# A change to a kernel

A Trainium2 kernel in raw Bass. Each change is traced through the code before it is run; then its result is given, and at the end why.

## The inputs

From the reference program:

~~~python
kernel_name = 'mk_adaln_ffn_d1_seqx_r4_936328'
_drawn_inputs = setup_inputs
def setup_inputs(seed: int=0):
    np.random.seed(seed)
    _w = jnp.asarray
    def _rec_inputs():
        import jax
        import jax.numpy as jnp
        _rk = jax.random.key(seed)
        x = -1.394e-06 + 0.9999 * jax.random.normal(jax.random.fold_in(_rk, 1), (16, 256, 512), jnp.float32)
        _lenS = 256 - jax.random.randint(jax.random.fold_in(_rk, 7), (16,), 0, max(1, 256 // 4) + 1, jnp.int32)
        _lenS2 = 256 - jax.random.randint(jax.random.fold_in(_rk, 8), (16,), 0, max(1, 256 // 4) + 1, jnp.int32)
        cond_2048 = -0.00499425 + 1.0058 * jax.random.normal(jax.random.fold_in(_rk, 11), (16, 512), jnp.float32)
        return (x, cond_2048)
    x, cond_2048 = _rec_inputs()
    def _L0_cond_setup():
        import jax, jax.numpy as jnp
        import numpy as np
        B, T, D = (16, 128, 512)
        key = jax.random.key(seed)
        k0, k1, k2, k3 = jax.random.split(key, 4)
        scale = 1.0 / np.sqrt(D)
        return {'initial_state': jax.random.normal(k0, (B, D), jnp.float32), 'inputs': jax.random.normal(k1, (B, T, D), jnp.float32), 'W_ih': jax.random.normal(k2, (D, 3 * D), jnp.float32) * scale, 'W_hh': jax.random.normal(k3, (D, 3 * D), jnp.float32) * scale, 'b_ih': jnp.zeros((3 * D,), jnp.float32), 'b_hh': jnp.zeros((3 * D,), jnp.float32)}
    _L0_cond_all = _L0_cond_setup()
    _L0_cond_in = {k: v for k, v in _L0_cond_all.items() if k in ('W_ih', 'W_hh', 'b_ih', 'b_hh')}
    del _L0_cond_all
    def _L0_ffn_setup():
        import jax, jax.numpy as jnp
        import numpy as np
        TOP_K = 2
        key = jax.random.key(seed)
        ks = jax.random.split(key, 5)
        B, T, D, E, H = (4, 512, 512, 8, 352)
        s = 1.0 / np.sqrt(D)
        sh = 1.0 / np.sqrt(H)
        return {'x': jax.random.normal(ks[0], (B, T, D), dtype=jnp.float32), 'Wg': jax.random.normal(ks[1], (E, D), dtype=jnp.float32) * s, 'W1': jax.random.normal(ks[2], (E, H, D), dtype=jnp.float32) * s, 'W2': jax.random.normal(ks[3], (E, H, D), dtype=jnp.float32) * s, 'W3': jax.random.normal(ks[4], (E, D, H), dtype=jnp.float32) * sh}
    _L0_ffn_all = _L0_ffn_setup()
    _L0_ffn_in = {k: v for k, v in _L0_ffn_all.items() if k in ('Wg', 'W1', 'W2', 'W3')}
    del _L0_ffn_all
    return {'x': x, 'cond_2048': cond_2048, 'L0_cond_W_ih': _L0_cond_in['W_ih'], 'L0_cond_W_hh': _L0_cond_in['W_hh'], 'L0_cond_b_ih': _L0_cond_in['b_ih'], 'L0_cond_b_hh': _L0_cond_in['b_hh'], 'L0_ffn_Wg': _L0_ffn_in['Wg'], 'L0_ffn_W1': _L0_ffn_in['W1'], 'L0_ffn_W2': _L0_ffn_in['W2'], 'L0_ffn_W3': _L0_ffn_in['W3']}
def setup_inputs(seed=0):
    import zlib
    import numpy as np
    out = dict(_drawn_inputs(seed))
    spreads = {'L0_cond_b_ih': (0.0, 0.1), 'L0_cond_b_hh': (0.0, 0.323)}
    factors = {'cond_2048': 3.616}
    for name, (base, spread) in spreads.items():
        noise = np.random.default_rng([zlib.crc32(name.encode()), seed]).standard_normal(out[name].shape)
        drawn = base * np.exp(spread * noise) if base else spread * noise
        out[name] = jnp.asarray(drawn.astype(out[name].dtype))
    for name, factor in factors.items():
        out[name] = (out[name] * factor).astype(out[name].dtype)
    return out
~~~

## The kernel

This version passes the check below. Parts that the changes do not touch are left out, as marked.

~~~python
from contextlib import ExitStack
import concourse.bass as bass
from concourse import mybir
F32 = mybir.dt.float32
F32R = mybir.dt.float32r
F16 = mybir.dt.float16
I32 = mybir.dt.int32
U32 = mybir.dt.uint32
ALU = mybir.AluOpType
ACT = mybir.ActivationFunctionType
AX_X = mybir.AxisListType.X
RMAX = bass.bass_isa.ReduceOp.max
P = 128
def gru_moe_kernel(nc, x_feat, x_tok, h0_feat, w_hh, b_feat, w_gate, w_units, w_inproj, out):
    CHUNKS, _, K, CHUNK_TOK = x_feat.shape
    B = h0_feat.shape[2]
    D = K * P
    M = 3 * K
    E = w_gate.shape[2]
    UNITS = w_units.shape[0]
    HE = UNITS * P // E
    WI = w_inproj.shape[0]
    MW = M // WI
    NTOK = CHUNKS * CHUNK_TOK
    T = NTOK // B
    BS = 4
    BTOK = BS * B
    UNITS_X = NTOK // P
    GS = P // B
    GROUPS = NTOK // P
    CAP = NTOK
    SLOTS = CAP // P
    DUMMY = E * SLOTS
    TILES = (2 * NTOK + E * (P - 1)) // P
    FULL = -((E * (P - 1) - 2 * NTOK) // P)
    NOBODY = 1 << 20
# ... lines 37 to 51 stand in the diff
        return (j + 7) // 2 if j < FULL else GROUPS
    BLOCKS = T // BS
    BATCH = M // 2
    def batch_at(t):
# ... lines 56 to 66 stand in the diff
        if (t + 1 - FIRST) % CYCLE == 0 and t + 1 >= FIRST:
            work += [("X", (t + 1 - FIRST) // CYCLE)]
        return work
    main = [b for t in range(T) for b in blocks(t)]
    LAST = GROUPS - 1
    tail = [("R1", LAST)]
    for j in range(MAIN_TILES, TILES + 2):
# ... lines 74 to 80 stand in the diff
            tail += [("B", j)]
        if j == MAIN_TILES:
            tail += [("R2", LAST)]
        if j - 1 < TILES:
            tail += [("T", j - 1)]
    TR_NO = {b: n for n, b in enumerate([b for b in main + tail if b[0] in ("T", "R1")
                                              or b[0] == "X" and b[1] <= MAIN_TILES])}
# ... lines 88 to 90 left out
    for b in main + tail:
# ... lines 92 to 117 left out
    with ExitStack() as ctx:
        def sb(name, shape, dt=F32):
            return ctx.enter_context(nc.sbuf_tensor(name, shape, dt))
        def ps(name, shape, dt=F32):
            return ctx.enter_context(nc.psum_tensor(name, shape, dt))
        def sem(name):
            return ctx.enter_context(nc.semaphore(name))
        ident = sb("ident", [P, P], F16)
        earlier = sb("earlier", [P, P], F16)
        ones = sb("ones", [P, P], F16)
# ... lines 128 to 137 left out
        mags = sb("mags", [P, 12])
# ... lines 139 to 156 left out
        xgt = sb("xgt", [P, 4 * D], F16)
# ... lines 158 to 163 left out
        WORK = 4 * D
        work = sb("work", [P, WORK // 4 + 2 * HE + HB * P])
# ... lines 166 to 190 left out
        top = sb("top", [P, 8])
# ... lines 192 to 200 left out
        pos_i = sb("pos_i", [P, 2], I32)
# ... lines 202 to 210 left out
        fold = sb("fold", [P, E])
        taken = sb("taken", [P, 1])
        next_v = sb("next_v", [P, E])
# ... lines 214 to 220 stand in the diff
        tsc = sb("tsc", [P, 4, 4])
        wi_sum = sb("wi_sum", [P, WI])
        wi_max_sb = sb("wi_max_sb", [P, WI])
        wi_pw = sb("wi_pw", [P, WI])
# ... lines 225 to 230 stand in the diff
        h_tok = nc.dram_tensor("h_tok", [NTOK, 2 * D], F16, kind="Internal").ap()
        meta = nc.dram_tensor("meta", [(DUMMY + 1) * P, 2], F32, kind="Internal").ap()
        gr_ps = ps("gr_ps", [P, K, 2, B])
# ... lines 234 to 238 left out
        gi_ps = ps("gi_ps", [P, 512])
        y_ps = ps("y_ps", [P, 512])
        tr_ps = ps("tr_ps", [P, 1024], F16)
        BATCH_BANKS = (gi_ps, b_ps)
        def route_ps(g):
            return a_ps if g < LAST else gi_ps
        small_loaded = sem("small_loaded")
# ... lines 246 to 252 stand in the diff
        consts = sem("consts")
        setup = sem("setup")
        whh_mag = sem("whh_mag")
        mags_summed = sem("mags_summed")
        max_ready = sem("max_ready")
        wi_mag = sem("wi_mag")
        wi_max = sem("wi_max")
        wi_scaled = sem("wi_scaled")
        wi_hi = sem("wi_hi")
# ... lines 262 to 272 stand in the diff
        gi_mm = sem("gi_mm")
        gi_taken = sem("gi_taken")
        gates_open = sem("gates_open")
# ... lines 276 to 313 left out
        def h_parts(t):
            g, s = divmod(t, GS)
            return hlog[:, g % 2, :, :, s * B:(s + 1) * B]
        def raw_in(e, w):
            if e == E - 1:
                return (place(7, RAW3, RAW3 + RAW2), place(7, 0, RAW2), work[:, 0:HB * D])[w]
            return place(RAW_SLOT[e], *((0, RAW2), (RAW2, RAW3), (RAW3, SLOT))[w])
        def split_out(e, w, i):
            at, size = ((UP1, UP2 // 2), (UP2, UP2 // 2), (UP3, HB * D))[w]
            return wexp[:, e, at + i * size:at + (i + 1) * size]
        def weights(e, w, i):
            at, size = ((UP1, UP2 // 2), (UP2, UP2 // 2), (UP3, HB * D))[w]
            return wexp[:, bass.ds(e, 1), at + i * size:at + (i + 1) * size]
# ... lines 327 to 333 stand in the diff
        def _(sp):
            def load_x(u):
                if u:
                    sp.wait_ge(x_lo, u)
# ... lines 338 to 344 stand in the diff
                    while r < (e + 1) * HE:
                        u, r0 = divmod(r, P)
                        n = min(P - r0, (e + 1) * HE - r)
                        sp.dma_start(up[:, :, r - e * HE:r - e * HE + n],
                                     w_units[u][:, w * K * P:(w + 1) * K * P].rearrange("p (c h) -> p c h", h=P)
                                     [:, :, r0:r0 + n]).then_inc(got, 16)
                        r += n
                    return
                rows = w_units.rearrange("u p n -> (u p) n")[:, 2 * K * P:3 * K * P]
                for b in range(HB):
                    n = min(P, HE - b * P)
# ... lines 356 to 364 stand in the diff
                sp.wait_ge(list_ready, g + 1)
                return sp.value_load(tile_list[j:j + 1, g:g + 1], min_val=0, max_val=DUMMY)
            def load_meta(j, v):
                sp.wait_ge(meta_stored, 32 * (min(stage(j), LAST) + 1))
                if j >= RING:
                    sp.wait_ge(y_added, 16 * (j - RING + 1))
                sp.dma_start(mt[:, j % RING], meta[bass.ds(v * P, P), :]).then_inc(mt_loaded[j % RING], 16)
            def load_scales(j, v):
                if j >= 4:
                    sp.wait_ge(ffn_ops, ffn(j - 4, "DOWN_SCALE"))
                elif j == 0:
                    sp.wait_ge(prep_scale, E)
                sp.dma_start(tsc[:, j % 4], etab[:, bass.ds((v >> 5) & 7, 1), :].rearrange("p o n -> p (o n)")
# ... lines 378 to 382 left out
            def store_rows(g):
                sp.wait_ge(tr_taken, TR_NO["R1", g] + 1)
                sp.dma_start(h_tok[g * P:(g + 1) * P], xrow[:]).then_inc(h_stored, 16)
            load_x(0)
            sp.dma_start(h_now[:, 1], h0_feat).then_inc(small_loaded, 16)
            sp.dma_start(bias[:], b_feat).then_inc(small_loaded, 16)
            sp.dma_start(wg_raw[:], w_gate).then_inc(small_loaded, 16)
            for k in range(K):
                sp.dma_start(whh_raw[:, k], w_hh[:, k]).then_inc(whh_loaded[k], 16)
            for p in range(WI):
                sp.dma_start(wi_raw(p), w_inproj[p]).then_inc(wi_loaded[p], 16)
            sp.wait_ge(wi_loaded[WI - 1], 16)
            load_x(1)
            sp.wait_ge(consts, 2)
            for e in range(3):
                load_raw(e)
            sp.wait_ge(filled, 1)
# ... lines 400 to 406 stand in the diff
                    i = OUT_AT.index(t)
                    sp.dma_start(out[i * n:(i + 1) * n], x_tok[i * n:(i + 1) * n]).then_inc(out_ready, 16)
                if t % GS == 6 and t // GS + 2 < UNITS_X:
                    load_x(t // GS + 2)
                if t % GS == 3 and t >= GS:
                    store_rows(t // GS - 1)
# ... lines 413 to 420 stand in the diff
            G = nc.gpsimd
            n_list = [0]
            def chain(ins):
                n_list[0] += 1
                ins.then_inc(list_ops, 1)
                pool.wait_ge(list_ops, n_list[0])
            def gather(j):
                pool.wait_ge(mt_loaded[j % RING], 16 * (j // RING + 1))
                there = min(stage(j), LAST) + 1
                pool.wait_ge(h_stored, 16 * there)
                if j - 2 > MAIN_TILES:
                    pool.wait_ge(x_mm, j - 2 - MAIN_TILES)
                elif j == MAIN_TILES + 1:
                    pool.wait_ge(gi_mm, 2 * BLOCKS)
                elif j:
                    last = j - 1 if j <= MAIN_TILES else j - 2
                    pool.wait_ge(tr_mm, TR_NO["X", last] + 1)
                else:
                    pool.wait_ge(prep_mag, 3 * E)
# ... lines 440 to 443 left out
            def add_rows(j):
                pool.wait_ge(y_taken, j + 1)
                if j:
                    pool.wait_ge(y_added, 16 * j)
                else:
                    pool.wait_ge(out_ready, 16 * len(OUT_AT))
                pool.indirect_dma_start(
                    out=out, out_offset=bass.IndirectOffsetOnAxis(ap=mt[:, j % RING, 0:1].bitcast(I32), axis=0),
                    in_=ysc[y_slot(j)], in_offset=None, compute_op=ALU.add,
                    bounds_check=NTOK - 1, oob_is_err=False).then_inc(y_added, 16)
# ... lines 454 to 463 left out
            def grow(g):
# ... lines 465 to 471 left out
                else:
                    chain(G.tensor_scalar(grown, fill[:], 0.0, None, ALU.is_gt))
                for i in range(3):
                    n = 1 << i
                    chain(G.tensor_tensor(scan[:, i + 1, E:2 * E], scan[:, i, E:2 * E],
                                          scan[:, i, E - n:2 * E - n], ALU.add))
                chain(G.tensor_tensor(ahead[:], row_no[:], tiles[:], ALU.subtract))
                chain(G.tensor_scalar(mine[:], scan[:, 3, E:2 * E], ahead[:, 0:1], None, ALU.is_equal))
                chain(G.tensor_tensor(mine[:], mine[:], grown, ALU.mult))
                chain(G.tensor_tensor(fold[:], mine[:], next_v[:], ALU.mult))
                for n in (4, 2, 1):
                    chain(G.tensor_tensor(fold[:, 0:n], fold[:, 0:n], fold[:, n:2 * n], ALU.add))
                chain(G.tensor_tensor(taken[:], taken[:], fold[:, 0:1], ALU.add))
                chain(G.tensor_tensor(tiles[:], tiles[:], scan[:, 3, 2 * E - 1:2 * E], ALU.add))
# ... lines 486 to 496 stand in the diff
            chain(G.affine_select(out=square[:, 0], in_=square[:, 0], compare_op=ALU.not_equal, fill=1.0,
# ... lines 498 to 506 stand in the diff
            pool.sem_inc(filled, 1)
            for raw in [raw_in(e, 2) for e in (0, 1, 2, 7)]:
                chain(G.memset(raw[HE - (HB - 1) * P:P, (HB - 1) * D:HB * D], 0.0))
            chain(G.memset(scan[:], 0.0))
            chain(G.memset(fill[:], 0.0))
            chain(G.memset(tiles[:], 0.0))
            chain(G.memset(taken[:], float(DUMMY)))
# ... lines 514 to 531 stand in the diff
                if t % GS == 4 and t >= GS:
                    append(t // GS - 1)
                    grow(t // GS - 1)
                for j in range(TILES):
                    if t == base(j) + 7:
# ... lines 537 to 546 stand in the diff
                if j >= MAIN_TILES + 2:
                    add_rows(j - 2)
            add_rows(TILES - 2)
            add_rows(TILES - 1)
            pool.wait_ge(y_added, 16 * TILES)
        @block.scalar
        def _(act):
# ... lines 554 to 561 stand in the diff
                             accum_out=x_sum[:]).then_inc(x_mag, 1)
            def x_high(u):
                act.wait_ge(x_scaled, u + 1)
                if u:
                    act.wait_ge(gi_mm, 4 * u)
                S.activation(xs[:, 0], x_raw[:], ACT.Copy, scale=x_sc[:]).then_inc(x_hi, 1)
            def wi_magnitude(p):
                act.wait_ge(wi_loaded[p], 16)
                if p:
                    act.wait_ge(wi_mag, p)
                else:
                    act.wait_ge(whh_mag, K)
                S.activation(prep_junk, wi_raw(p), ACT.Abs, accum_out=wi_sum[:, p:p + 1]).then_inc(wi_mag, 1)
            def wi_high(p):
                act.wait_ge(wi_scaled, p + 1)
# ... lines 577 to 585 stand in the diff
                            if e == 0:
                                act.wait_ge(setup, N_SETUP)
                            if e == 2:
                                act.wait_ge(wi_lo, WI)
                            if e == 4:
                                act.wait_ge(meta_filled, 16)
                            act.wait_ge(prep_lo, 3 * e)
                        if e == E - 1:
                            act.wait_ge(prep_lo, 3 * e + i)
                        S.activation(split_out(e, w, 0), raw_in(e, w), ACT.Copy, scale=prep_sc[:, w:w + 1]
                                     ).then_inc(prep_hi, 1)
            def seed(gh, values, seeded):
                S.activation(gh[:], values.unsqueeze(2).to_broadcast([P, K, 2, B]), ACT.Copy,
                             scale=scale(SC_SEED)).then_inc(seeded, 1)
            def gi_of(t, gate):
                i, at = t // BS, t % BS * B
                if t % BS == 0:
                    act.wait_ge(gi_taken, WI * i + 2 + gate)
                return gi[:, i % 2, gate * K:(gate + 1) * K, at:at + B]
            def gru_acts(t):
                act.wait_ge(gru_ops, gru(t, "R"))
                S.activation(rs[:], rpre[:], ACT.Sigmoid, scale=scale(SC_INV)).then_inc(sig_r, 1)
# ... lines 608 to 613 left out
                S.activation(nt[:], npre[:], ACT.Tanh).then_inc(tanh_n, 1)
                act.wait_ge(gru_ops, gru(t, "Z"))
                S.activation(zs[:], zpre[:], ACT.Sigmoid, scale=scale(SC_MINUS)).then_inc(sig_z, 1)
                if t + 1 < T and (t + 1) % BS:
                    seed(gz_ps, gi_of(t + 1, 1), z_seeded)
            def gate_sigmoid(j):
# ... lines 620 to 623 left out
                S.activation(sig[:], a_ps[:, 0:HE], ACT.Sigmoid, scale=inverse(j, 0)).then_inc(sig_a, 1)
# ... lines 625 to 628 left out
            def hidden_hi(j):
# ... lines 630 to 632 left out
                S.activation(hid16[:, 0, 0:HE], hid[:], ACT.Copy, scale=hscale[:, 0:1]).then_inc(hid_hi, 1)
            def take_turned(j):
# ... lines 635 to 637 left out
                S.copy(hidT[:].rearrange("p c t -> p (c t)"), tr_ps[:, 0:2 * HB * P]).then_inc(tr_taken, 1)
            def take_x(j):
                if j:
                    act.wait_ge(b_mm, j if j <= MAIN_TILES else j - 1)
                dst = xT[x_slot(j)].rearrange("p c t -> p (c t)")
                if j <= MAIN_TILES:
                    act.wait_ge(tr_mm, TR_NO["X", j] + 1)
                    S.copy(dst, tr_ps[:]).then_inc(tr_taken, 1)
                else:
                    act.wait_ge(x_mm, j - MAIN_TILES)
                    S.copy(dst, gn_bank[:].bitcast(F16)).then_inc(x_taken, 1)
            def take_rows(g):
# ... lines 650 to 652 left out
                act.wait_ge(x_mag, min(g + 3, UNITS_X))
                S.copy(xrow[:], tr_ps[:]).then_inc(tr_taken, 1)
            def take_y(j):
                act.wait_ge(d_mm, j + 1)
                if j:
                    act.wait_ge(y_added, 16 * (j if j < MAIN_TILES else j - 1))
                S.activation(ysc[y_slot(j)], y_ps[:], ACT.Copy, scale=yscale[:, j % 2:j % 2 + 1]
                             ).then_inc(y_taken, 1)
            def probabilities(g):
                act.wait_ge(route_ops, route(g, "GAP"))
                for i in range(2):
                    S.activation(meta_sb[:, g, i, 1:2], gap[:], ACT.Sigmoid,
                                 scale=sc[:, SC_GAP + i:SC_GAP + i + 1]).then_inc(probs, 1)
            x_magnitude(0)
            for k in range(K):
# ... lines 668 to 670 left out
                S.activation(prep_junk, whh_raw[:, k], ACT.Abs, accum_out=mags[:, k:k + 1]).then_inc(whh_mag, 1)
            x_high(0)
            wi_magnitude(0)
            for p in range(1, WI):
# ... lines 675 to 680 stand in the diff
            seed(gn_ps, bhn[:], n_seeded)
            seed(gz_ps, gi_of(0, 1), z_seeded)
            for t in range(T):
                gru_acts(t)
                j, s = divmod(t - FIRST, CYCLE)
                if j >= 0:
# ... lines 687 to 690 left out
                    elif s == 1:
                        magnitude(j)
                    elif s == 2:
# ... lines 694 to 696 left out
                if t >= GS and t % GS == 2:
                    take_rows(t // GS - 1)
                if t >= GS and t % GS == 3:
# ... lines 700 to 707 stand in the diff
                if t + 1 < T and (t + 1) % BS == 0:
                    seed(gz_ps, gi_of(t + 1, 1), z_seeded)
            take_rows(LAST)
            for j in range(MAIN_TILES, TILES):
# ... lines 712 to 714 left out
                if j > MAIN_TILES:
                    take_y(j - 2)
                else:
                    probabilities(LAST)
# ... lines 719 to 725 left out
        def _(dve):
            V = nc.vector
            n_setup = [0]
            def chain(ins):
# ... lines 730 to 740 stand in the diff
                V.scalar_tensor_tensor(out=xs[:, 1], in0=x_raw[:], scalar=x_sc[:], in1=xs[:, 0],
                                       op0=ALU.mult, op1=ALU.subtract).then_inc(x_lo, 1)
            def wi_scale(p):
                dve.wait_ge(wi_max, p + 1)
                powers(wi_pw[:, p:p + 1], wi_sc[:, p:p + 1], wi_max_sb[:, p:p + 1])
                chain(V.tensor_scalar(gi_inv[:, 0, p:p + 1], wi_pw[:, p:p + 1], 2.0 ** -28, x_pw[:],
                                      ALU.mult, ALU.mult))
                dve.sem_inc(wi_scaled, 1)
            def wi_low(p):
                dve.wait_ge(wi_hi, p + 1)
                V.scalar_tensor_tensor(out=wih[:, p, 1], in0=wi_raw(p), scalar=wi_sc[:, p:p + 1], in1=wih[:, p, 0],
                                       op0=ALU.mult, op1=ALU.subtract).then_inc(wi_lo, 1)
            def take_batch(n):
                i, q = divmod(n, 2)
                dve.wait_ge(gi_mm, n + 1)
                for a in range(2):
                    p = 2 * q + a
                    m = MW * p
                    V.scalar_tensor_tensor(
                        out=gi[:, i % 2, m:m + MW],
                        in0=BATCH_BANKS[q][:, a * MW * BTOK:(a + 1) * MW * BTOK].rearrange("p (m t) -> p m t", t=BTOK),
                        scalar=gi_inv[:, i // 2 % 2, p:p + 1],
                        in1=gi_bias[:, m:m + MW].unsqueeze(2).to_broadcast([P, MW, BTOK]),
                        op0=ALU.mult, op1=ALU.add).then_inc(gi_taken, 1)
            def powers(pw, s, mag):
                chain(V.tensor_scalar(mag, mag, 2.0 ** -40, None, ALU.max))
                chain(V.tensor_scalar(pw.bitcast(I32), mag.bitcast(I32), 0x7F800000, None, ALU.bitwise_and))
                chain(V.tensor_scalar(s.bitcast(I32), pw.bitcast(I32), -1.0, float((127 + 14 + 127) << 23),
# ... lines 769 to 790 stand in the diff
                                               in1=split_out(e, w, 0), op0=ALU.mult, op1=ALU.subtract
                                               ).then_inc(prep_lo, 1)
            def gru_step(t):
                now, new = t % 2, (t + 1) % 2
                i, at = t // BS, t % BS * B
                gi_n = gi[:, i % 2, 2 * K:M, at:at + B]
# ... lines 797 to 801 left out
                def halves(dst, gh):
                    op(V.tensor_reduce(dst, gh[:].rearrange("p k a b -> p k b a"), AX_X, ALU.add))
                if t % BS == 0:
                    dve.wait_ge(gi_taken, WI * (i + 1))
# ... lines 806 to 903 left out
            chain(V.tensor_reduce(mags[:, 5:6], h_now[:, 1].rearrange("p k b -> p (k b)"), AX_X, ALU.max,
                                  apply_absolute_value=True))
            chain(V.tensor_reduce(mags[:, 6:7], wg_raw[:].rearrange("p k e -> p (k e)"), AX_X, ALU.max,
                                  apply_absolute_value=True))
# ... lines 908 to 912 left out
            dve.sem_inc(mags_summed, 1)
            dve.wait_ge(max_ready, 1)
# ... lines 915 to 929 left out
            for k in range(K):
                chain(V.tensor_scalar(whh[:, 0, k], whh_raw[:, k], scale(SC_W), None, ALU.mult))
            for k in range(K):
                chain(V.scalar_tensor_tensor(out=whh[:, 1, k], in0=whh_raw[:, k], scalar=scale(SC_W),
                                             in1=whh[:, 0, k], op0=ALU.mult, op1=ALU.subtract))
                wi_scale(k)
                if k:
                    wi_low(k - 1)
            assert n_setup[0] == N_SETUP, n_setup
# ... lines 939 to 944 stand in the diff
                    take_batch(work[1])
                j, s = divmod(t - FIRST, CYCLE)
                if j >= 0:
                    if s == 0:
                        gate(j)
                    elif s == 1:
                        hidden(j)
                    elif s == 2:
# ... lines 953 to 955 left out
                if t >= GS:
                    g, s = divmod(t - GS, GS)
                    if s == 2:
                        choose(g)
                    elif s == 3:
                        take_ranks(g)
                    elif s == 4:
# ... lines 963 to 972 stand in the diff
                hidden(j)
                if j == MAIN_TILES:
                    take_ranks(LAST)
                    positions(LAST)
# ... lines 977 to 979 left out
        def _(pe):
            def recur(t):
                h = h_parts(t - 1 if t else 2 * GS - 1)
# ... lines 983 to 1005 left out
            def project(n):
                i, q = divmod(n, 2)
                pe.wait_ge(x_lo, i // 2 + 1)
                if n >= 2:
# ... lines 1010 to 1015 stand in the diff
                    if n < 2 and b == 0:
                        pe.wait_ge(wi_lo, p + 1)
                    for c, (x_part, w_part) in enumerate(PARTS):
                        for k in range(K):
                            mm = pe.matmul(BATCH_BANKS[q][:, m * BTOK:(m + 1) * BTOK],
                                           wih[:, p, w_part, (b * K + k) * P:(b * K + k + 1) * P],
                                           xs[:, x_part, k, at:at + BTOK],
# ... lines 1023 to 1025 left out
            def expert_of(j):
                g = stage(j)
                pe.wait_ge(list_ready, g + 1)
                v = pe.value_load(tile_list[j:j + 1, g:g + 1], min_val=0, max_val=DUMMY)
                experts[j] = (v >> 5) & 7
            def up(j, w):
                if w == 0:
                    if j <= MAIN_TILES:
                        pe.wait_ge(tr_taken, TR_NO["X", j] + 1)
                    else:
                        pe.wait_ge(x_taken, j - MAIN_TILES)
                    if j:
                        pe.wait_ge(ffn_ops, ffn(j - 1, "GATE"))
                    else:
                        pe.wait_ge(prep_lo, 3 * E)
                    if ROUTED_BEFORE_A[j]:
                        pe.wait_ge(route_ops, route(ROUTED_BEFORE_A[j] - 1, "COUNT"))
                else:
                    if j:
                        pe.wait_ge(ffn_ops, ffn(j - 1, "HID"))
                    pe.wait_ge(gi_taken, 2 * (BATCH_BEFORE_B[j] + 1))
                dst = (a_ps, b_ps)[w][:, 0:HE]
                for i, (a, b) in enumerate(PARTS):
                    part = weights(experts[j], w, b).rearrange("p o (k h) -> p (o k) h", k=K)
                    for k in range(K):
                        mm = pe.matmul(dst, xT[x_slot(j)][:, a * K + k], part[:, k],
# ... lines 1052 to 1058 stand in the diff
                    dst = gn_bank[:].bitcast(F16)
                    if j - 1 > MAIN_TILES:
                        pe.wait_ge(x_taken, j - 1 - MAIN_TILES)
                elif TR_NO["X", j]:
                    pe.wait_ge(tr_taken, TR_NO["X", j])
                for c in range(2 * K):
                    mm = pe.transpose(dst[:, c * P:(c + 1) * P], xg[x_slot(j)][:, c * P:(c + 1) * P], ident[:])
                mm.then_inc(tr_mm if j <= MAIN_TILES else x_mm, 1)
            def turn_hidden(j):
# ... lines 1068 to 1070 left out
                for i in range(2):
                    for b in range(HB):
                        at = (i * HB + b) * P
# ... lines 1074 to 1087 left out
            def turn_rows(g):
# ... lines 1089 to 1094 left out
                if g == LAST:
                    pe.wait_ge(gru_ops, gru(T - 1, "H_LO"))
                    pe.wait_ge(gi_taken, WI * BLOCKS)
                h = hlog[:, g % 2]
                for i in range(2):
                    for k in range(K):
                        at = (i * K + k) * P
                        mm = pe.transpose(tr_ps[:, at:at + P], h[:, k, i], ident[:])
# ... lines 1103 to 1107 left out
                                       start=(i == 0 and k == 0), stop=(i == 1 and k == K - 1))
                mm.then_inc(score_mm, 1)
            def ranks(g):
                pe.wait_ge(route_ops, route(g, "PAIRS"))
# ... lines 1112 to 1120 stand in the diff
                elif kind == "T":
                    turn_hidden(n)
                elif kind == "X":
                    turn_x(n)
                elif kind == "D0":
                    down(n, DOWN[0:5])
                elif kind == "D1":
                    down(n, DOWN[5:9])
                elif kind == "R1":
                    turn_rows(n)
                elif kind == "R2":
# ... lines 1132 to 1147 left out
def kernel(x, cond_2048, L0_cond_W_ih, L0_cond_W_hh, L0_cond_b_ih, L0_cond_b_hh,
# ... lines 1149 to 1154 left out
    B, T, D = x.shape
    K, M = D // P, 3 * D // P
    E, H, _ = np.asarray(L0_ffn_W1).shape
    STEPS, WI = 32, 4
    CHUNKS, TOK = T // STEPS, STEPS * B
# ... lines 1160 to 1190 left out
~~~

## The check

Each version is built for the chip and then run in the instruction-level simulator with its race detector on. The run must end, and the outputs must be finite and agree with the reference within bounds. A version can fail by a data race, a semaphore race, a deadlock, NaN or inf, wrong values, a read of memory that it has not written, or a refusal by the build. The simulator fills memory that was never written with NaN and refuses most reads of bytes that still belong to an earlier tile.

## Change 1, to the kernel above

~~~diff
--- before.py
+++ after.py
@@ -37,15 +37,15 @@
     HB = 3
     PARTS = ((0, 0), (0, 1), (1, 0))
     assert GS == 8 and E == 8 and HE == 352 and TILES == 71 and FULL == 57
-    FIRST = 48
+    FIRST = 52
     CYCLE = 4
     MAIN_TILES = (T - FIRST) // CYCLE
-    MAG_AT = (0, 4, 8, 13, 17, 23, 27, 37)
+    MAG_AT = tuple((5 * e, 5 * e + 1, 5 * e + 2) for e in range(7)) + ((41, 42, 38),)
+    HIGH_AT = tuple((5 * e + 5, 5 * e + 6, 5 * e + 7) for e in range(7)) + ((45, 47, 49),)
+    ORDER = ((0, 1, 2),) * 7 + ((1, 0, 2),)
     RAW_SLOT = (7, 6, 5, 6, 7, 6, 7, 7)
     RAW_AFTER = {3: 1, 4: 0, 5: 3, 6: 4, 7: 6}
-    ORDER = ((0, 1, 2),) * 7 + ((1, 0, 2),)
-    SPLIT_STEP = (1,) * 7 + (2,)
-    OUT_AT = (10, 18, 29, 38)
+    OUT_AT = (12, 22, 32, 42)
     def base(j):
         return FIRST + CYCLE * j
     def stage(j):
@@ -56,11 +56,17 @@
         i, s = divmod(t, BS)
         return [("G", 2 * (i + 1) + s - 2)] if s >= 2 and i + 1 < BLOCKS else []
     def blocks(t):
-        work = batch_at(t)
+        work = [("P1", e) for e in range(E) if t == max(MAG_AT[e]) + 1]
+        work += [("P2", e) for e in range(E) if t == max(MAG_AT[e]) + 2]
+        if t // GS + 1 < UNITS_X and t % GS < 2:
+            work += [("X1" if t % GS == 0 else "X2", t // GS + 1)]
+        work += batch_at(t)
         j, s = divmod(t - FIRST, CYCLE)
         if j >= 0:
             before = [("T", j - 1)], [("D0", j - 1)], [("D1", j - 1)], []
             work += ([("A", j)], [("B", j)], [], [])[s] + (before[s] if j else [])
+        if t >= FIRST - 3 and s == 1:
+            work += [("E", j + 1)]
         g, s = divmod(t - GS, GS)
         if g >= 0 and s in (2, 3):
             work += [("R1" if s == 2 else "R2", g)]
@@ -74,7 +80,7 @@
         if j < TILES:
             tail += [("A", j)]
         if j + 1 < TILES:
-            tail += [("X", j + 1)]
+            tail += [("E", j + 1), ("X", j + 1)]
         if j - 2 >= MAIN_TILES - 1:
             tail += [("D0", j - 2), ("D1", j - 2)]
         if j < TILES:
@@ -214,7 +220,10 @@
         tiles = sb("tiles", [P, 1])
         tile_list = sb("tile_list", [P, GROUPS + 1], I32)
         prep_sum = sb("prep_sum", [P, 3])
-        prep_max_sb = sb("prep_max_sb", [P, 3])
+        prep_bits = sb("prep_bits", [P, 3], I32)
+        prep_exp = sb("prep_exp", [P, 3], F16)
+        prep_top = sb("prep_top", [P, 1])
+        prep_diag = sb("prep_diag", [P, 3], F16)
         prep_pw = sb("prep_pw", [P, 3])
         prep_sc = sb("prep_sc", [P, 3])
         etab = sb("etab", [P, E, 4])
@@ -225,6 +234,10 @@
         wi_sc = sb("wi_sc", [P, WI])
         x_sum = sb("x_sum", [P, 1])
         x_max_sb = sb("x_max_sb", [P, 1])
+        x_bits = sb("x_bits", [P, 1], I32)
+        x_exp = sb("x_exp", [P, 1], F16)
+        x_top = sb("x_top", [P, 1])
+        x_diag = sb("x_diag", [P, 1], F16)
         x_pw = sb("x_pw", [P, 1])
         x_sc = sb("x_sc", [P, 1])
         gi_inv = sb("gi_inv", [P, 2, WI])
@@ -246,7 +259,7 @@
         whh_loaded = [sem(f"whh_loaded_{k}") for k in range(K)]
         x_loaded = sem("x_loaded")
         wi_loaded = [sem(f"wi_loaded_{p}") for p in range(WI)]
-        raw_loaded = [sem(f"raw_loaded_{e}") for e in range(E)]
+        raw_loaded = [[sem(f"raw_loaded_{e}_{w}") for w in range(3)] for e in range(E)]
         filled = sem("filled")
         meta_filled = sem("meta_filled")
         out_ready = sem("out_ready")
@@ -262,11 +275,18 @@
         wi_lo = sem("wi_lo")
         x_mag = sem("x_mag")
         x_max = sem("x_max")
+        x_measured = sem("x_measured")
+        x_turned = sem("x_turned")
+        x_topped = sem("x_topped")
+        x_spread = sem("x_spread")
         x_scaled = sem("x_scaled")
         x_hi = sem("x_hi")
         x_lo = sem("x_lo")
         prep_mag = sem("prep_mag")
-        prep_max = sem("prep_max")
+        prep_measured = sem("prep_measured")
+        prep_turned = sem("prep_turned")
+        prep_topped = sem("prep_topped")
+        prep_spread = sem("prep_spread")
         prep_scale = sem("prep_scale")
         prep_hi = sem("prep_hi")
         prep_lo = sem("prep_lo")
@@ -327,7 +347,12 @@
         def wi_raw(p):
             n = MW * K * P
             return spare[:, 2 * SLOT + p * n:2 * SLOT + (p + 1) * n]
-        RAW_DMAS = [16 * (2 * (((e + 1) * HE - 1) // P - e * HE // P + 1) + HB) for e in range(E)]
+        RAW_DMAS = [[16 * n for n in (u, u, HB)] for u in
+                    (((e + 1) * HE - 1) // P - e * HE // P + 1 for e in range(E))]
+        TURNED = y_ps[0:3, 0:P]
+        SPREAD = y_ps[:, P:P + 3]
+        X_TURNED = gi_ps[0:1, BATCH * BTOK:BATCH * BTOK + P]
+        X_SPREAD = gi_ps[:, 0:1]
         N_BIAS, N_CONSTS, N_SETUP = 2, 21, 64
         block = ctx.enter_context(nc.Block())
         @block.sync
@@ -338,7 +363,7 @@
                 c, at = divmod(u * P, CHUNK_TOK)
                 sp.dma_start(x_raw[:], x_feat[c][:, :, at:at + P]).then_inc(x_loaded, 16)
             def load_units(e, w):
-                got = raw_loaded[e]
+                got = raw_loaded[e][w]
                 if w < 2:
                     up = raw_in(e, w).rearrange("p (k h) -> p k h", k=K)
                     r = e * HE
@@ -356,9 +381,13 @@
                     sp.dma_start(raw_in(e, 2)[0:n, b * D:(b + 1) * D],
                                  rows[e * HE + b * P:e * HE + b * P + n]).then_inc(got, 16)
             def load_raw(e):
-                if e in RAW_AFTER:
-                    sp.wait_ge(prep_lo, 3 * (RAW_AFTER[e] + 1))
-                for w in range(3):
+                for w in ORDER[RAW_AFTER[e]] if e in RAW_AFTER and e < E - 1 else (2, 1, 0):
+                    if e in RAW_AFTER and e < E - 1:
+                        sp.wait_ge(prep_lo, 3 * RAW_AFTER[e] + w + 1)
+                    elif e == E - 1:
+                        sp.wait_ge(prep_lo, 3 * (RAW_AFTER[e] + (w < 2)))
+                        if w == 2:
+                            sp.wait_ge(prep_mag, 3 * (E - 1))
                     load_units(e, w)
             def tile_of(j):
                 g = stage(j)
@@ -400,7 +429,7 @@
             sp.dma_start(meta.rearrange("(p n) c -> p (n c)", p=P), filler[:]).then_inc(meta_filled, 16)
             for t in range(T):
                 for e, before in RAW_AFTER.items():
-                    if t == MAG_AT[before] + 8:
+                    if t == HIGH_AT[before][0] + 1:
                         load_raw(e)
                 if t in OUT_AT:
                     n = NTOK // len(OUT_AT)
@@ -413,8 +442,9 @@
                 for j in range(TILES):
                     if t == base(j) - 6:
                         take_up(j)
-            store_rows(LAST)
             for j in range(MAIN_TILES + 2, TILES):
+                if stage(j) == LAST and stage(j - 1) < LAST:
+                    store_rows(LAST)
                 take_up(j)
         @block.gpsimd
         def _(pool):
@@ -486,11 +516,6 @@
                 chain(G.tensor_tensor(tiles[:], tiles[:], scan[:, 0, 2 * E:2 * E + 1], ALU.add))
                 chain(G.tensor_tensor(next_v[:], next_v[:], grown, ALU.add))
                 G.tensor_copy(tile_list[:, g:g + 1], taken[:]).then_inc(list_ready, 1)
-            def most_of_x(u):
-                pool.wait_ge(x_mag, u + 1)
-                if u:
-                    pool.wait_ge(x_scaled, u)
-                G.partition_all_reduce(x_max_sb[:], x_sum[:], P, RMAX).then_inc(x_max, 1)
             chain(G.memset(square[:, 0], 0.0))
             chain(G.memset(square[:, 1], 1.0))
             chain(G.iota(row_i[:], pattern=[[0, 1]], base=0, channel_multiplier=1))
@@ -498,9 +523,6 @@
                                   base=0, pattern=[[-1, P]], channel_multiplier=1))
             G.affine_select(out=square[:, 1], in_=square[:, 1], compare_op=ALU.is_gt, fill=0.0,
                             base=0, pattern=[[1, P]], channel_multiplier=-1).then_inc(consts, 1)
-            most_of_x(0)
-            pool.wait_ge(mags_summed, 1)
-            G.partition_all_reduce(mags[:, 7:10], mags[:, 4:7], P, RMAX).then_inc(max_ready, 1)
             chain(G.memset(filler[:], 0.0))
             chain(G.iota(filler[:].rearrange("p (n c) -> p n c", c=2)[:, :, 0:1].bitcast(I32),
                          pattern=[[0, DUMMY + 1], [0, 1]], base=NOBODY, channel_multiplier=0))
@@ -514,18 +536,14 @@
             chain(G.iota(meta_sb[:, :, :, 0:1].rearrange("p g i c -> p g (i c)").bitcast(I32),
                          pattern=[[P, GROUPS], [0, 2]], base=0, channel_multiplier=1))
             pool.sem_inc(consts, 1)
+            pool.wait_ge(x_mag, 1)
+            G.partition_all_reduce(x_max_sb[:], x_sum[:], P, RMAX).then_inc(x_max, 1)
+            pool.wait_ge(mags_summed, 1)
+            G.partition_all_reduce(mags[:, 7:10], mags[:, 4:7], P, RMAX).then_inc(max_ready, 1)
             for p in range(WI):
                 pool.wait_ge(wi_mag, p + 1)
                 G.partition_all_reduce(wi_max_sb[:, p:p + 1], wi_sum[:, p:p + 1], P, RMAX).then_inc(wi_max, 1)
             for t in range(T):
-                for e in range(E):
-                    if t == MAG_AT[e] + 2:
-                        pool.wait_ge(prep_mag, 3 * (e + 1))
-                        if e:
-                            pool.wait_ge(prep_scale, e)
-                        G.partition_all_reduce(prep_max_sb[:], prep_sum[:], P, RMAX).then_inc(prep_max, 1)
-                if t % GS == 1 and t // GS + 1 < UNITS_X:
-                    most_of_x(t // GS + 1)
                 for j in range(TILES):
                     if t == base(j) - 4:
                         gather(j)
@@ -537,10 +555,10 @@
                         add_rows(j)
             gather(MAIN_TILES + 1)
             gather(MAIN_TILES + 2)
+            add_rows(MAIN_TILES - 1)
             append(LAST)
             grow(LAST)
             grow(GROUPS)
-            add_rows(MAIN_TILES - 1)
             for j in range(MAIN_TILES, TILES):
                 if j + 3 < TILES:
                     gather(j + 3)
@@ -554,8 +572,10 @@
             S = nc.scalar
             def x_magnitude(u):
                 act.wait_ge(x_loaded, 16 * (u + 1))
-                if u:
-                    act.wait_ge(x_max, u)
+                if u > 1:
+                    act.wait_ge(x_measured, u - 1)
+                elif u:
+                    act.wait_ge(x_max, 1)
                 if u >= 3:
                     act.wait_ge(h_stored, 16 * (u - 2))
                 S.activation(xrow[:, 0:K * P], x_raw[:].rearrange("p k t -> p (k t)"), ACT.Abs,
@@ -577,9 +597,20 @@
                 S.activation(wih[:, p, 0], wi_raw(p), ACT.Copy, scale=wi_sc[:, p:p + 1]).then_inc(wi_hi, 1)
             def prep(t):
                 for e in range(E):
-                    s = t - MAG_AT[e]
-                    i, off = divmod(s - 4, SPLIT_STEP[e])
-                    if 0 <= i < 3 and off == 0:
+                    if t in MAG_AT[e]:
+                        w = MAG_AT[e].index(t)
+                        act.wait_ge(raw_loaded[e][w], RAW_DMAS[e][w])
+                        if e:
+                            act.wait_ge(prep_measured, e)
+                        if t:
+                            act.wait_ge(prep_mag, sum(a < t for at in MAG_AT for a in at))
+                        else:
+                            act.wait_ge(wi_mag, WI)
+                        raw = raw_in(e, w)
+                        S.activation(xgt[:, 0:raw.shape[1]], raw, ACT.Abs, accum_out=prep_sum[:, w:w + 1]
+                                     ).then_inc(prep_mag, 1)
+                    if t in HIGH_AT[e]:
+                        i = HIGH_AT[e].index(t)
                         w = ORDER[e][i]
                         act.wait_ge(prep_scale, e + 1)
                         if i == 0:
@@ -675,6 +706,7 @@
                 wi_magnitude(p)
                 wi_high(p - 1)
             wi_high(WI - 1)
+            x_magnitude(1)
             act.wait_ge(setup, N_SETUP)
             act.wait_ge(gates_open, 1)
             seed(gr_ps, gi_of(0, 0), r_seeded)
@@ -700,8 +732,8 @@
                     probabilities(t // GS - 1)
                 if t >= FIRST - 1 and s == CYCLE - 1:
                     take_x(j + 1)
-                if t % GS == 0 and t // GS + 1 < UNITS_X:
-                    x_magnitude(t // GS + 1)
+                if t % GS == 6 and t // GS + 2 < UNITS_X:
+                    x_magnitude(t // GS + 2)
                 if t % GS == 4 and t // GS + 1 < UNITS_X:
                     x_high(t // GS + 1)
                 prep(t)
@@ -730,11 +762,34 @@
                 n_setup[0] += 1
                 ins.then_inc(setup, 1)
                 dve.wait_ge(setup, n_setup[0])
+            def exponents(bits, exp, sums):
+                chain(V.tensor_scalar(bits, sums.bitcast(I32), 0x7F800000, None, ALU.bitwise_and))
+                return V.tensor_scalar(exp, bits, 2.0 ** -23, 87.0, ALU.mult, ALU.max)
+            def largest(top, diag, turned, n):
+                chain(V.tensor_reduce(top[0:n], turned, AX_X, ALU.max))
+                return V.tensor_scalar(diag[0:n, 0:n], ident[0:n, 0:n], top[0:n, 0:1], None, ALU.mult)
+            def scales(pw, s, spread):
+                chain(V.tensor_scalar(pw.bitcast(I32), spread, 2.0 ** 23, None, ALU.mult))
+                chain(V.tensor_scalar(s.bitcast(I32), spread, -(2.0 ** 23), float((127 + 14 + 127) << 23),
+                                      ALU.mult, ALU.add))
+            def x_measure(u):
+                dve.wait_ge(x_mag, u + 1)
+                if u > 1:
+                    dve.wait_ge(x_turned, u - 1)
+                exponents(x_bits[:], x_exp[:], x_sum[:]).then_inc(x_measured, 1)
+            def x_largest(u):
+                dve.wait_ge(x_turned, u)
+                if u > 1:
+                    dve.wait_ge(x_spread, u - 1)
+                largest(x_top, x_diag, X_TURNED, 1).then_inc(x_topped, 1)
             def x_scale(u):
-                dve.wait_ge(x_max, u + 1)
-                powers(x_pw[:], x_sc[:], x_max_sb[:])
                 if u:
+                    dve.wait_ge(x_spread, u)
+                    scales(x_pw[:], x_sc[:], X_SPREAD)
                     chain(V.tensor_scalar(gi_inv[:, u % 2], wi_pw[:], 2.0 ** -28, x_pw[:], ALU.mult, ALU.mult))
+                else:
+                    dve.wait_ge(x_max, 1)
+                    powers(x_pw[:], x_sc[:], x_max_sb[:])
                 dve.sem_inc(x_scaled, 1)
             def x_low(u):
                 dve.wait_ge(x_hi, u + 1)
@@ -769,22 +824,25 @@
                                       ALU.mult, ALU.add))
             def prep(t):
                 for e in range(E):
-                    s = t - MAG_AT[e]
-                    if 0 <= s < 3:
-                        dve.wait_ge(raw_loaded[e], RAW_DMAS[e])
-                        V.tensor_reduce(prep_sum[:, s:s + 1], raw_in(e, s), AX_X, ALU.max,
-                                        apply_absolute_value=True).then_inc(prep_mag, 1)
-                    if s == 3:
-                        dve.wait_ge(prep_max, e + 1)
+                    s = t - max(MAG_AT[e])
+                    if s == 0:
+                        dve.wait_ge(prep_mag, 3 * (e + 1))
+                        exponents(prep_bits[:], prep_exp[:], prep_sum[:]).then_inc(prep_measured, 1)
+                    elif s == 1:
+                        dve.wait_ge(prep_turned, e + 1)
+                        largest(prep_top, prep_diag, TURNED, 3).then_inc(prep_topped, 1)
+                    elif s == 2:
+                        dve.wait_ge(prep_spread, e + 1)
                         if e:
                             dve.wait_ge(prep_hi, 3 * e)
-                        powers(prep_pw[:], prep_sc[:], prep_max_sb[:])
+                            dve.wait_ge(prep_lo, 3 * e)
+                        scales(prep_pw[:], prep_sc[:], SPREAD)
                         chain(V.tensor_scalar(etab[:, e, 0:2], prep_pw[:, 0:2], 2.0 ** -14, scale(SC_IH),
                                               ALU.mult, ALU.mult))
                         V.tensor_scalar(etab[:, e, 2:4], prep_pw[:, 2:3].to_broadcast([P, 2]), 2.0 ** -28, None,
                                         ALU.mult).then_inc(prep_scale, 1)
-                    i, off = divmod(s - 5, SPLIT_STEP[e])
-                    if 0 <= i < 3 and off == 0:
+                    if t - 1 in HIGH_AT[e]:
+                        i = HIGH_AT[e].index(t - 1)
                         w = ORDER[e][i]
                         dve.wait_ge(prep_hi, 3 * e + i + 1)
                         V.scalar_tensor_tensor(out=split_out(e, w, 1), in0=raw_in(e, w), scalar=prep_sc[:, w:w + 1],
@@ -939,6 +997,7 @@
             wi_low(WI - 1)
             take_batch(0)
             take_batch(1)
+            x_measure(1)
             for t in range(T):
                 gru_step(t)
                 for work in batch_at(t):
@@ -963,10 +1022,14 @@
                         positions(g)
                 prep(t)
                 if t // GS + 1 < UNITS_X:
-                    if t % GS == 3:
+                    if t % GS == 0:
+                        x_largest(t // GS + 1)
+                    elif t % GS == 1:
                         x_scale(t // GS + 1)
                     elif t % GS == 5:
                         x_low(t // GS + 1)
+                    elif t % GS == 7 and t // GS + 2 < UNITS_X:
+                        x_measure(t // GS + 2)
             choose(LAST)
             for j in range(MAIN_TILES, TILES):
                 gate(j)
@@ -1010,6 +1073,8 @@
                     pe.wait_ge(gi_taken, 2 * (n - 1))
                 if q and n > 1 and B_BEFORE_BATCH[n]:
                     pe.wait_ge(ffn_ops, ffn(B_BEFORE_BATCH[n] - 1, "HID"))
+                if n >= 2 and not q:
+                    pe.wait_ge(x_scaled, i // 2 + 1)
                 at = i % 2 * BTOK
                 for m in range(BATCH):
                     p, b = divmod(q * BATCH + m, MW)
@@ -1052,7 +1117,6 @@
                                        start=(i == 0 and k == 0), stop=(i == 2 and k == K - 1))
                 mm.then_inc((a_mm, b_mm)[w], 1)
             def turn_x(j):
-                expert_of(j)
                 pe.wait_ge(x_gathered[j % 2], 16 * (j // 2 + 1))
                 dst = tr_ps[:]
                 if j > MAIN_TILES:
@@ -1112,9 +1176,34 @@
                 pe.matmul(route_ps(g)[:, 0:E], earlier[:], pairs[:], start=True, stop=True)
                 pe.matmul(route_ps(g)[:, E:2 * E], ones[:], pairs[:], start=True, stop=True
                           ).then_inc(rank_mm, 1)
+            def turn_exponents(e):
+                pe.wait_ge(prep_measured, e + 1)
+                if e:
+                    pe.wait_ge(prep_scale, e)
+                pe.matmul(TURNED, prep_exp[:], ident[:], start=True, stop=True).then_inc(prep_turned, 1)
+            def spread_exponents(e):
+                pe.wait_ge(prep_topped, e + 1)
+                pe.matmul(SPREAD, ones[0:3, :], prep_diag[0:3, :], start=True, stop=True).then_inc(prep_spread, 1)
+            def turn_x_exponent(u):
+                pe.wait_ge(x_measured, u)
+                pe.wait_ge(gi_taken, 8 * u - 6)
+                pe.matmul(X_TURNED, x_exp[:], ident[:], start=True, stop=True).then_inc(x_turned, 1)
+            def spread_x_exponent(u):
+                pe.wait_ge(x_topped, u)
+                pe.matmul(X_SPREAD, ones[0:1, :], x_diag[0:1, :], start=True, stop=True).then_inc(x_spread, 1)
             def run(work):
                 kind, n = work[0], work[1]
-                if kind == "A":
+                if kind == "P1":
+                    turn_exponents(n)
+                elif kind == "P2":
+                    spread_exponents(n)
+                elif kind == "X1":
+                    turn_x_exponent(n)
+                elif kind == "X2":
+                    spread_x_exponent(n)
+                elif kind == "E":
+                    expert_of(n)
+                elif kind == "A":
                     up(n, 0)
                 elif kind == "B":
                     up(n, 1)
~~~

### Trace

1. The hunks, in order.
- FIRST becomes 52. MAG_AT and HIGH_AT become per-matrix tables, and OUT_AT moves.
- `blocks` gains P1, P2, X1, X2 and E, and the tail gains E.
- New SBUF tiles: prep_bits/exp/top/diag and the x_ counterparts.
- raw_loaded becomes 24 semaphores. New handshakes are measured, turned, topped and spread, for both prep and x.
- TURNED and SPREAD lie in y_ps; X_TURNED and X_SPREAD lie in gi_ps.
- SP: load_raw is ordered by matrix, and store_rows(LAST) moves into the tail loop.
- Pool: the per-expert and per-unit reductions go, the start-up reductions move later, and add_rows(MAIN_TILES - 1) moves up.
- ACT: absolute sums replace the DVE maxima for prep, and x_magnitude is retimed to residue 6.
- DVE: exponents, largest, scales and retimed x work.
- PE: `project` gains a wait on x_scaled, and four matmul helpers are added.

2. Sizes. GS = 8 gives B = 16 and BTOK = 64. K = 4, M = 12 and BATCH = 6. TILES = 71 fits NTOK = 4096, so T = 256 and UNITS_X = 32. X_TURNED starts at column 6*64 = 384 and ends at 512, inside the bank. New SBUF is a few dozen bytes per partition, and xgt is reused as the Abs destination (1408 or 1536 of 2048 columns).

3. Is the exponent arithmetic exact? `bits` keeps an exponent field, and times 2^-23 it gives an integer up to 254, exact in fp16. The floor of 87 equals the old 2^-40 clamp. The fp16 matmul with `ident` gives [3,128]. `diag[k,k] = top[k]`, and `ones[0:3, :]` sums it back onto 128 partitions. `spread*2^23` and `(268 - spread)*2^23` have few significant bits and stay below 2^31, since spread is at least 87 and at most 254. Sums instead of maxima only lower the scaled values by some bits, which the high and low fp16 parts cover. Closed.

4. prep handshakes, e = 0: MAG at t = 0, 1, 2; measured at 2; P1 at 3; scale at 4; HIGH at 5, 6, 7; LOW at 6, 7, 8. For e = 1, the scale at 9 follows `dve.wait_ge(prep_lo, 3 * e)`. TURNED for e waits `prep_scale, e`, which follows the chained reads of SPREAD. For e = 7: MAG at 41, 42, 38, P1 at 43, P2 at 44, HIGH at 45, 47, 49. The first down block D0 of tile 0 is at t = 57, after y_ps is free of exponents. gather(0) at t = 48 waits `prep_mag, 3 * E`, which covers the Abs writes to xgt.

5. Raw loads. e = 3 starts at HIGH_AT[1][0]+1 = 11 and waits prep_lo 4, 5, 6, all given by t = 13, before MAG at 15. e = 7 starts at t = 36: matrix 2 waits prep_lo 18 and prep_mag 21, and the others wait prep_lo 21, given at t = 38, before MAG at 41. No cycle appears.

6. Tail. MAIN_TILES = 51. stage(54) = 30 and stage(55) = 31, so store_rows(LAST) precedes take_up(55). gather(53) and gather(54) need 31 stored groups, and group 30 is stored in the main loop. gather(55) comes after append(LAST), by when SP can store the last group. Closed.

7. x rows. x_magnitude(u) at t = 8(u-2)+6 waits h_stored for u-2 groups, whose last store is at residue 3 of the same eight steps. x_measure waits x_mag, and from u = 2 also x_turned. x_exp is therefore safe. N_SETUP holds, because x_scale(0) keeps `powers` and x_measure(1) comes after the assert.

8. gi_ps entry side. Batches are taken with two gi_taken increments each. X1 for u = 1 waits 8-6 = 2, so batch 0 is taken. For u = 2, at t = 8, the last even batch is 4, needing 10 = 16-6. For u = 3 it is batch 8, needing 18 = 24-6. The write into X_TURNED is ordered after the batch read. X2 waits x_topped, which comes after the read of X_TURNED.

9. gi_ps exit side. X_SPREAD is `gi_ps[:, 0:1]`, which overlaps column 0 of the next even batch. X2 for u = 1 runs at t = 1, and DVE reads X_SPREAD in x_scale(1) at the end of its t = 1 work. The next even batch is G 2 at t = 2, since batch_at gives 2*(0+1)+2-2. What holds its first matmul until both DVE reads in `scales` finish?
- `pe.wait_ge(x_lo, i // 2 + 1)` with i = 1 asks for 1, met by unit 0.
- `gi_taken, 2 * (n - 1)` asks for 2, met by batch 0.
- The new `pe.wait_ge(x_scaled, i // 2 + 1)` asks for 1, met by x_scale(0); x_scale(1) gives 2.

So none of the three covers the read.

10. Is the same true later? X2 for u = 2 is at t = 9 and x_scale(2) gives x_scaled = 3. G 6 at t = 10 has i = 3, so it asks for x_scaled 2 and x_lo 2. For u = 31, at t = 241, the scale gives 32, while G 122 at t = 242 has i = 61 and asks for 31. Every unit is one short. At i = 2 the wait asks for 2, which x_lo 2 already implies, so the added wait orders nothing new.

11. Might the recurrence order it? PE's recur(2) uses h from step 1, which gru_step(1) completes. On DVE, x_scale(1) stands after gru_step(1), and its two reads of X_SPREAD follow that completion. The `x_spread` increment only tells DVE that the write is done. Seeds come from ACT after gru_ops of the gates, earlier than x_scale. Some body lines of recur and the PE loop are left out. The printed dependencies offer no edge from x_scale(1) to G 2.

12. Consequence. A PE write meets a DVE read in the same bank, all quadrants, and the same column. The Trainium skill, on PSUM, says such simultaneous accesses from two engines raise PSUM_COLLISION and that the hardware does not stall. Even with the timing apart, the pair is unordered and the race detector looks for that. If batch data were read first, the scale would be wrong too.

13. Weighing. Steps 3 to 8 close. Step 9 is an unordered overwrite of X_SPREAD by project, present for all 31 later units and met first at t = 2. It ranks above any value error, which would need an unlucky schedule. The forecast is a data race on gi_ps, with some doubt left because the PE loop's hidden lines could hold another wait.

Verdict before the run: it fails with a data race (chance of passing: 13 in 100).

### Result

The version failed with a data race.

~~~text
PsumBankConflict: PSUM bank conflict (core 0): PE WRITE(gi_ps) and the earlier DVE READ(gi_ps) both use PSUM bank 5, partitions 0-31, and nothing orders them: the earlier instruction is DVE instruction #99 and engine PE is only synchronized with DVE instructions through #97.
Prior Instruction I-9627 : DVE TensorScalarPtr wait:S[setup]>=67 out=[dt.int32@x_sc_set:[[1, 128], [1, 1]]] in=[dt.float32@gi_ps_set:[[512, 128], [1, 1]], -8388608, 2248146944] op0=AluOpType.mult reverse0=False op1=AluOpType.add reverse1=False apply_transpose=False is_tensor_scalar_addr=False is_scalar_tensor_tensor=False is_tensor_tensor_scan=False negate_second_output=False  update:S[setup]++1
Current Instruction I-18905 :  PE Matmult wait:S[x_scaled]>=1 out=[dt.float32@gi_ps_set:[[512, 128], [1, 64]]] in=[dt.float16@xs_set+64:[[1024, 128], [1, 64]], dt.float16@wih_set:[[12288, 128], [1, 128]]] start_tensor_calc=True stop_tensor_calc=False tile_size=(128, 128) tile_position=(0, 0) 
~~~

## Trying a fix

Step 9 found this: I-18905, the matmul waiting `x_scaled` >= 1, is batch G 2, and I-9627 is the `X_SPREAD` read in `scales`. A repair must ask for u + 1 at i = 2u - 1, capped at UNITS_X because i = 63 would otherwise ask for 33.

~~~diff
--- before.py
+++ after.py
@@ -1075,5 +1075,5 @@
                     pe.wait_ge(ffn_ops, ffn(B_BEFORE_BATCH[n] - 1, "HID"))
                 if n >= 2 and not q:
-                    pe.wait_ge(x_scaled, i // 2 + 1)
+                    pe.wait_ge(x_scaled, min((i + 1) // 2 + 1, UNITS_X))
                 at = i % 2 * BTOK
                 for m in range(BATCH):
~~~

G 2 now waits for 2 and G 122 for 32, each given after both reads of `X_SPREAD`; even i keeps its count. No cycle appears: `x_scale(u)` needs only X2, which PE issues one step before the batch, and earlier DVE work. The cap keeps i = 63 reachable. The remaining risk is a second race or value error hidden by the stop at t = 2, since the y_ps exchange and the tail have not run. Chance of passing: 80 in 100.

The patched version deadlocked.

~~~text
DeadlockException: Deadlock detected!
simulate(): machine quiescent with 5 timeline(s) still parked — deadlock:
  Core 0: ACT waits for SP, SP waits for DVE, DVE waits for ACT.
  Core 0: ACT is stuck at I-4959 (EventSemaphore, just before kernel.py:581): x_loaded (Sem105) is 32 and must be >= 48. SP I-114 (DMACopy, kernel.py:364) would add 16, but comes 6 instructions after I-106, where SP is stuck; 29 more instructions would add to it.
  Core 0: SP is stuck at I-106 (DMACopy, kernel.py:373): prep_lo (Sem163) is 1 and must be >= 2. DVE I-9792 (TensorScalarPtr, kernel.py:848) would add 1, but comes 12 instructions after I-9772, where DVE is stuck; 22 more instructions would add to it.
[cut]
~~~

### A second try, on top of the first

The race on gi_ps is gone, and a deadlock that it hid now shows; the message is cut after SP. ACT, in `x_magnitude(2)` at t = 6, wants `x_loaded` 48. SP issues `load_raw(4)` first at t = 6 and waits for `prep_lo` 2. That count follows the HIGH of t = 6, which ACT issues after `x_magnitude(2)`. The line at fault is `if t == HIGH_AT[before][0] + 1:`, with its per-matrix waits. The slip recurs at t = 21: `load_raw(5)` waits for `prep_lo` 12, whose HIGH is at t = 22, behind `x_magnitude(4)`, while `load_x(4)` stands after it on SP. Swapping the two loads within one t would miss that case. A repair must start the raw loads once the third LOW's step is reached, HIGH_AT[before][0] + 3.

~~~diff
--- before.py
+++ after.py
@@ -430,5 +430,5 @@
             for t in range(T):
                 for e, before in RAW_AFTER.items():
-                    if t == HIGH_AT[before][0] + 1:
+                    if t == HIGH_AT[before][0] + 3:
                         load_raw(e)
                 if t in OUT_AT:
~~~

The raw loads move to t = 8, 13, 23, 28 and 38, before their MAG steps 20, 15, 25, 30 and 38. `load_x(2)` and `load_x(4)` now precede them. At t = 38 `load_x(6)` follows `load_raw(7)`, whose last wait, `prep_lo` 21, needs no HIGH later than that of t = 37, so no cycle forms. Slot guards are unchanged. The FFN and tail have still not run, and their left-out lines carry most of the remaining risk. Chance of passing: 77 in 100.

The patched version passed the check.

The passing run confirms the two edits together; the patched version was not run on a chip. They cure both faults and keep the change. What they give up is an earlier start of raw loads 3, 6 and 7, which formed no cycle. "A repair must start the raw loads" is too strong: issuing `load_x(2)` and `load_x(4)` ahead of the blocking waits would also do. "before its MAG steps" fails for `load_raw(7)`: both fall at t = 38.

## Why change 1 failed

A reader's release count must name the unit whose scratch is overwritten. That comes from the code's order of X2, `x_scale` and G; the missing order comes from the message. Before the change no `X_SPREAD` lay in gi_ps, so the waits of `project` sufficed.

The second rule: a queue that works in program order must not hold a load which another engine awaits behind a wait which that engine satisfies only later. Before the change, `load_raw` started at `MAG_AT[before] + 8`, and ACT reached the splits it waited for without needing a load queued behind it.

On silicon the missing order on gi_ps could give wrong data: the PSUM page of the Trainium skill says a TensorE write meeting a VectorE read in one bank and quadrant raises PSUM_COLLISION and mostly corrupts the read. That overlap is not run here.

The trace in hindsight. Step 9 decided the race, and step 10 showed the same shortfall at i = 3 and i = 61. Step 5 is false where it says "No cycle appears": it checked the raw loads against their MAG steps, but not against the `load_x` that stands behind them on SP. Step 4 gives the HIGH and LOW steps that the check needed. Step 13 repeats the slip where it says "Steps 3 to 8 close": step 5 does not. Step 11 rested partly on left-out lines of `recur` and the PE loop; the first message settles that doubt, and with it the hidden-wait doubt of step 13. The passing run of the patched version supports the closures of steps 3, 4 and 6 to 8, whose lines the patch left alone, apart from the start of the raw loads.

To carry over. When a change parks a small scratch result in a PSUM bank that a later matmul overwrites, compute the later writer's wait value for the first odd and even trips and check that it counts the scratch reader's own unit, not the one before it. When it also splits a queue's wait into finer ones, check what stands behind each of them in that queue.
